# A change to a kernel

A Trainium2 kernel in raw Bass. Each change is traced through the code before it is run; then its result is given, and at the end why.

## The inputs

The reference program's inputs, by name, type and shape:

~~~text
L0_attn_x: float32 [4, 512, 128]
L0_attn_norm_w: float32 [128]
L0_attn_Wq: float32 [128, 128]
L0_attn_Wk: float32 [128, 128]
L0_attn_Wv: float32 [128, 128]
L0_attn_Wbeta: float32 [8, 128]
L0_attn_bbeta: float32 [8]
L0_attn_Wig: float32 [8, 128]
L0_attn_big: float32 [8]
L0_attn_Wog: float32 [8, 128]
L0_attn_bog: float32 [8]
L0_attn_Wout: float32 [128, 128]
L0_attn_bout: float32 [128]
L0_ffn_weight: float32 [128, 128]
L0_ffn_aux_weight1: float32 [128, 128]
L0_ffn_aux_weight2: float32 [128, 128]
L0_ffn_bias: float32 [128]
L1_attn_weight: float32 [2048, 128]
L1_ffn_router_w: float32 [128, 8]
L1_ffn_router_b: float32 [8]
L1_ffn_w1: float32 [8, 128, 512]
L1_ffn_b1: float32 [8, 512]
L1_ffn_w2: float32 [8, 512, 128]
L1_ffn_b2: float32 [8, 128]
L1_ffn_game_emb: float32 [8, 128]
L2_attn_w_qkv: float32 [128, 384]
L2_attn_wo: float32 [128, 128]
L2_attn_lambda_q1: float32 [8]
L2_attn_lambda_q2: float32 [8]
L2_attn_lambda_k1: float32 [8]
L2_attn_lambda_k2: float32 [8]
L2_attn_norm_w: float32 [16, 8]
L2_ffn_router_w: float32 [8, 128]
L2_ffn_w1: float32 [8, 128, 512]
L2_ffn_w2: float32 [8, 512, 128]
L3_attn_Wq: float32 [128, 128]
L3_attn_Wk: float32 [128, 128]
L3_attn_Wv: float32 [128, 128]
L3_attn_norm_w: float32 [8, 16]
L3_attn_Wo: float32 [128, 128]
L3_attn_bo: float32 [128]
L3_attn_diff_weight: float32 []
L3_ffn_gate_w: float32 [128, 8]
L3_ffn_w1: float32 [8, 128, 64]
L3_ffn_w2: float32 [8, 64, 128]
L3_ffn_w3: float32 [8, 128, 64]
~~~

## The kernel

This version passes the check below. Parts that the changes do not touch are left out, as marked.

~~~python
from contextlib import ExitStack
import numpy as np
import concourse.bass as bass
from concourse import mybir
F32 = mybir.dt.float32
I32 = mybir.dt.int32
U32 = mybir.dt.uint32
BF16 = mybir.dt.bfloat16
ALU = mybir.AluOpType
ACT = mybir.ActivationFunctionType
AX = mybir.AxisListType.X
P = 128
B, L, C = 4, 512, 128
NT = B * L // P
# ... lines 15 to 20 left out
NH0, DH0 = 8, 16
# ... lines 22 to 28 left out
        self.sem = ctx.enter_context(nc.semaphore(name))
# ... lines 30 to 37 left out
class Chain:
    def __init__(self, eng, signal, base=0):
        self.eng, self.counted, self.base, self.n = eng, signal, base, 0
    def link(self, ins):
        self.n += 1
        ins.then_inc(self.counted.sem, 1)
        self.eng.wait_ge(self.counted.sem, self.counted.at(self.base + self.n))
def constants():
    r = np.arange(P)
    c = {"ident": np.eye(P, dtype=np.float32)}
    c["upto"] = (r[:, None] <= r[None, :]).astype(np.float32)
    c["after"] = (r[:, None] > r[None, :]).astype(np.float32)
# ... lines 50 to 55 stand in the diff
    cos = np.tile(np.cos(ang), (1, 2 * 2 * NH0)).astype(np.float32)
    sin = np.tile(np.concatenate([-np.sin(ang), np.sin(ang)], axis=1), (1, 2 * NH0)).astype(np.float32)
    c["cos"] = cos.reshape(TB, P, 256).transpose(1, 0, 2).reshape(P, -1)
    c["sin"] = sin.reshape(TB, P, 256).transpose(1, 0, 2).reshape(P, -1)
    c["prefer"] = np.tile((E - np.arange(E)).astype(np.float32), (P, 1))
    for k, n in SLOT_TILES.items():
        m = k * NT
        cols = [128.0 * np.arange(16), (np.arange(E)[None, :] < np.arange(E)[:, None]).reshape(-1), np.arange(P),
                1.0 + np.arange(m)]
        per_row = [r[:, None], (m + 1 + np.arange(n))[None, :] * P + r[:, None]]
        c[f"fixed{k}"] = np.concatenate([everywhere(np.concatenate(cols))] + per_row + [everywhere(np.arange(n))],
                                        axis=1).astype(np.float32)
    for kind, dv, group in ((2, 8, 2), (3, 16, 1)):
        sel = np.zeros((P, group, 4, dv + 1), np.float32)
        for q in range(group):
            for j in range(4):
                at = 32 * j + 16 * q
                sel[at:at + dv + 1, q, j] = np.eye(dv + 1, dtype=np.float32)
        c[f"sel{kind}"] = sel.reshape(P, group * 4 * (dv + 1))
    return c
def build(nc, a, out, upto=12, start=0):
    with ExitStack() as ctx:
# ... lines 78 to 83 left out
        k.load()
# ... lines 85 to 88 left out
class Kernel:
    def __init__(self, nc, ctx, a, out):
# ... lines 91 to 94 left out
        sb = self.sb
# ... lines 96 to 99 left out
        self.identb = sb("identb", [P, P], BF16)
# ... lines 101 to 103 left out
        self.psum = ctx.enter_context(nc.psum_tensor("psum", [P, 8, 512], F32))
        self.banks = [self.psum[:, i, :] for i in range(8)]
# ... lines 106 to 109 left out
        names = "fresh stats moments variance root shift rows rows_act turned ready".split()
        self.norm = {n: self.semaphore_of(f"norm_{n}") for n in names}
    def sb(self, name, shape, dt=F32, ctx=None):
        return (ctx or self.ctx).enter_context(self.nc.sbuf_tensor(name, shape, dt))
# ... lines 114 to 116 left out
    def dram(self, name, shape):
        if name not in self.drams:
            self.drams[name] = self.nc.dram_tensor(name, shape, F32).ap()
        return self.drams[name]
    def semaphore_of(self, name):
        if name not in self.named:
            self.named[name] = Signal(self.nc, self.ctx, name)
        return self.named[name]
    def load(self):
        nc, a = self.nc, self.a
        loaded = [self.semaphore_of(f"loaded{b}") for b in range(B)]
        consts = self.semaphore_of("loaded_consts")
        with nc.Block() as block:
            @block.sync
            def _(sp):
                for b in range(B):
                    sp.dma_start(self.X[:, b * TB:(b + 1) * TB, :], a["x"][:, b * TB:(b + 1) * TB, :]
                                 ).then_inc(loaded[b].sem, 16)
                sp.dma_start(self.ident[:], a["ident"]).then_inc(consts.sem, 16)
                sp.dma_start(self.prefer[:], a["prefer"]).then_inc(consts.sem, 16)
            @block.scalar
            def _(act):
                act.preload_act_table(ACT.Sqrt)
            @block.vector
            def _(dve):
                for b in range(B):
                    dve.wait_ge(loaded[b].sem, 16)
                    self.moments(dve, b)
                dve.wait_ge(consts.sem, 32)
                dve.tensor_copy(self.identb[:], self.ident[:])
                self.spread_of(dve)
        self.moments_passed()
    def store(self):
        stored = self.semaphore_of("stored")
        with self.nc.Block() as block:
            @block.sync
            def _(sp):
                sp.dma_start(self.out, self.X[:]).then_inc(stored.sem, 16)
                sp.wait_ge(stored.sem, 16)
    def moments(self, dve, b):
        S = self.norm
# ... lines 158 to 163 left out
        S = self.norm
# ... lines 165 to 169 left out
        S = self.norm
# ... lines 171 to 179 left out
    def norm_rows(self, dve):
        S, rs = self.norm, self.rs
# ... lines 182 to 184 left out
        for b in range(B):
            for t in range(b * TB, (b + 1) * TB - (1 if b else 0)):
                ins = dve.tensor_scalar(self.N[:, t, :], self.X[:, t, :], self.mv[:, t, 0:1], rs[:, 2, t:t + 1],
                                        ALU.subtract, ALU.mult)
# ... lines 189 to 194 left out
    def norm_last_row(self, act, b):
        S, rs = self.norm, self.rs
        act.wait_ge(S["shift"].sem, S["shift"].at(1))
        t = (b + 1) * TB - 1
        act.activation(self.N[:, t, :], self.X[:, t, :], ACT.Identity, bias=rs[:, 3, t:t + 1], scale=rs[:, 2, t:t + 1]
                       ).then_inc(S["rows_act"].sem, 1)
    def norm_take(self, act, b):
        S = self.norm
# ... lines 203 to 211 left out
        S = self.norm
# ... lines 213 to 217 left out
        S = self.norm
# ... lines 219 to 224 left out
        S = self.norm
# ... lines 226 to 230 left out
    def ffn0(self):
        nc, a = self.nc, self.a
        wload = self.semaphore_of("ffn0_weights")
# ... lines 234 to 244 left out
        folded = self.semaphore_of("ffn0_folded")
        folds = self.semaphore_of("ffn0_folds")
        lin = self.semaphore_of("ffn0_linear")
        biased = self.semaphore_of("ffn0_biased")
        tanhed = self.semaphore_of("ffn0_tanh")
        w, banks, X = self.f0w, self.banks, self.X
        fresh = self.norm["fresh"]
        with nc.Block() as block:
# ... lines 253 to 255 left out
            def _(pe):
                def linear(b):
                    self.norm_ready(pe, b)
                    for j in range(TB):
                        t = b * TB + j
                        last = pe.matmul(banks[b][:, j * P:(j + 1) * P], self.nT[:, t * P:(t + 1) * P],
                                         self.f0wc[:], start=True, stop=True)
                    last.then_inc(lin.sem, 1)
                self.norm_turn(pe, 0)
                self.norm_turn(pe, 1)
                if first:
                    pe.wait_ge(wload.sem, 32)
                    pe.matmul(banks[4][:, 0:P], w[:, 1, :], w[:, 0, :], start=True, stop=True).then_inc(folded.sem, 1)
                    pe.wait_ge(folds.sem, 1)
                    pe.matmul(banks[5][:, 0:P], self.f0wt[:], w[:, 2, :], start=True, stop=True).then_inc(folded.sem, 1)
                    pe.wait_ge(folds.sem, 2)
                for b in range(B):
                    linear(b)
                    if b + 2 < B:
                        self.norm_turn(pe, b + 2)
            @block.vector
            def _(dve):
                self.norm_rows(dve)
                if first:
                    dve.wait_ge(folded.sem, 1)
                    dve.tensor_copy(self.f0wt[:], banks[4][:, 0:P]).then_inc(folds.sem, 1)
                    dve.wait_ge(folded.sem, 2)
                    dve.tensor_copy(self.f0wc[:], banks[5][:, 0:P]).then_inc(folds.sem, 1)
                for b in range(B):
                    dve.wait_ge(lin.sem, lin.at(b + 1))
                    dve.tensor_tensor(y[:, b * TB:(b + 1) * TB, :], banks[b][:].rearrange("p (t c) -> p t c", t=TB),
                                      self.f0bias[:].unsqueeze(1).broadcast_to([P, TB, P]),
                                      ALU.add).then_inc(biased.sem, 1)
                for b in range(B):
                    dve.wait_ge(tanhed.sem, tanhed.at(b + 1))
                    s = slice(b * TB, (b + 1) * TB)
                    dve.scalar_tensor_tensor(out=X[:, s, :], in0=y[:, s, :], scalar=0.5, in1=X[:, s, :],
                                             op0=ALU.mult, op1=ALU.add).then_inc(fresh.sem, 1)
                    if b:
                        dve.wait_ge(fresh.sem, fresh.at(b))
                        self.moments(dve, b - 1)
                dve.wait_ge(fresh.sem, fresh.at(B))
                self.moments(dve, B - 1)
                self.spread_of(dve)
            @block.scalar
            def _(act):
                self.norm_columns(act)
                act.preload_act_table(ACT.Tanh)
                for b in range(B):
                    act.wait_ge(biased.sem, biased.at(b + 1))
                    s = slice(b * TB, (b + 1) * TB)
                    act.activation(y[:, s, :], y[:, s, :], ACT.Tanh).then_inc(tanhed.sem, 1)
                act.preload_act_table(ACT.Sqrt)
# ... lines 309 to 316 left out
    def gla(self):
        nc, a, X, nT, banks, psum = self.nc, self.a, self.X, self.nT, self.banks, self.psum
        stage = ExitStack()
        def sb(name, shape, dt=F32):
            return self.sb(f"g_{name}", shape, dt, stage)
        W3 = 3 * C
        NG = 3 * NH0
        WA = sb("WA", [P, W3 + NG])
        NWC = sb("NWC", [P, 1])
        GB = sb("GB", [P, NG])
        WO = sb("WO", [P, C])
        BO = sb("BO", [P, C])
        COS = sb("COS", [P, TB * 2 * C])
        SIN = sb("SIN", [P, TB * 2 * C])
        UPTO = sb("UPTO", [P, P])
        AFTER = sb("AFTER", [P, P])
        FUT = sb("FUT", [P, L])
        FUTB = sb("FUTB", [P, L], BF16)
# ... lines 335 to 343 stand in the diff
        EM = sb("EM", [P, NT, NH0])
        GV = sb("GV", [P, NT, NH0])
# ... lines 346 to 357 stand in the diff
        A = sb("A", [P, 2, NH0 * P])
        Y1 = sb("Y1", [P, C])
        Y2 = sb("Y2", [P, C])
        YO = sb("YO", [P, 2, C])
        YT = sb("YT", [P, 2, C])
        UM = sb("UM", [P, C])
        M = sb("M", [P, B, C])
# ... lines 365 to 384 stand in the diff
                    self.norm_turn(pe, b)
                pe.wait_ge(S["weighted"].sem, 1)
                for t in range(NT):
                    self.norm_ready(pe, t // TB)
                    last = pe.matmul(banks[0][:, t * NG:(t + 1) * NG], nT[:, t * P:(t + 1) * P], WA[:, W3:W3 + NG],
                                     start=True, stop=True)
# ... lines 391 to 398 stand in the diff
                act.preload_act_table(ACT.Exp)
                act.wait_ge(S["logs"].sem, 1)
# ... lines 401 to 408 stand in the diff
                                          ACT.Exp)
                last.then_inc(S["sumexp"].sem, 1)
            @block.vector
            def _(dve):
# ... lines 413 to 419 stand in the diff
                dve.tensor_scalar(WA[:], WA[:], NWC[:, 0:1], None, ALU.mult).then_inc(S["weighted"].sem, 1)
                self.norm_rows_done(dve, B - 1)
                dve.tensor_tensor(X[:], X[:], BO[:].unsqueeze(1).broadcast_to([P, NT, C]), ALU.add)
                dve.wait_ge(S["gates"].sem, 1)
                z, az, neg = Z[:, 0], Z[:, 1], Z[:, 2]
                ch.link(dve.tensor_tensor(z, banks[0][:, 0:NT * NG].rearrange("p (t g) -> p t g", g=NG),
                                          GB[:].unsqueeze(1).broadcast_to([P, NT, NG]), ALU.add))
                ch.link(dve.tensor_scalar(neg, z, -1.0, None, ALU.mult))
# ... lines 428 to 436 stand in the diff
                                          ALU.mult))
                dve.tensor_reduce(MD[:], Z[:, 0, :, 0:NH0], AX, ALU.add)
        class Item:
            def __init__(self, c, b, off=0, first=False, last=False):
                k, self.b = (b + off) // B, (b + off) % B
                self.real = not (first and b + off < 0) and not (last and b + off >= B)
# ... lines 443 to 447 left out
        def need(eng, name, it, done):
            if not (isinstance(it.n, int) and it.n + done <= 0):
                eng.wait_ge(S[name].sem, it.n + S[name].at(done))
# ... lines 451 to 453 left out
            with eng.Fori(1, TB - 1) as c:
                for b in range(B):
                    step(c, b, False, False)
            for b in range(B):
                step(TB - 1, b, False, True)
        def per_head(ap, it, w):
# ... lines 460 to 477 stand in the diff
                    if new.real:
                        stage_tile(new)
                    if nxt.real:
                        spread(nxt)
                for b in range(3):
                    stage_tile(Item(0, b))
                spread(Item(0, 0))
                drive(pool, step)
            @block.tensor
            def _(pe):
                def early(it):
                    need(pe, "tile", it, 1)
# ... lines 490 to 504 stand in the diff
                    need(pe, "qkTc", it, 0)
                    for s in range(2):
                        last = pe.transpose(banks[3][:, s * P:(s + 1) * P], QK[:, it.b, s * P:(s + 1) * P], self.ident[:])
                    last.then_inc(S["qkT"].sem, 1)
# ... lines 509 to 518 stand in the diff
                    pe.matmul(banks[6][:, 2 * C:3 * C], QK[:, it.b, C:2 * C], VE[:, it.b, :], start=True, stop=True)
                    pe.matmul(banks[6][:, C:2 * C], QKT[:, it.p, 0:P], M[:, it.b, :], start=True, stop=True)
                    need(pe, "attn", it, 1)
                    for h in range(NH0):
                        s = slice(h * DH0, (h + 1) * DH0)
                        last = pe.matmul(banks[6][:, s], A[:, it.p, h * P:(h + 1) * P], VG[:, it.b, s],
                                         start=True, stop=True)
                    last.then_inc(S["mixed"].sem, 1)
                def turn_out(it):
                    need(pe, "yo", it, 1)
                    need(pe, "x", it, 0)
                    pe.transpose(banks[7][:, P:2 * P], YO[:, it.p, :], self.ident[:]).then_inc(S["yT"].sem, 1)
                def out(it):
                    need(pe, "yTc", it, 1)
                    pe.matmul(banks[7][:, 0:C], YT[:, it.p, :], WO[:], start=True, stop=True).then_inc(S["outp"].sem, 1)
                def step(c, b, first, last):
                    old, now, nxt, new = (Item(c, b, off, first, last) for off in (-1, 0, 1, 2))
                    sim(now)
                    if old.real:
                        turn_out(old)
                    if nxt.real:
                        turn(nxt)
                    if new.real:
                        early(new)
# ... lines 543 to 548 stand in the diff
                drive(pe, step)
                turn_out(end)
                out(end)
            @block.scalar
            def _(act):
                act.preload_act_table(ACT.Exp)
# ... lines 555 to 562 stand in the diff
                def take_y(it):
                    need(act, "yT", it, 1)
                    act.activation(YT[:, it.p, :], banks[7][:, P:2 * P], ACT.Copy).then_inc(S["yTc"].sem, 1)
                def step(c, b, first, last):
                    old, nxt, new = (Item(c, b, off, first, last) for off in (-1, 1, 2))
                    if old.real:
# ... lines 569 to 571 left out
                    if new.real:
                        decay(new)
                decay(Item(0, 0))
                decay(Item(0, 1))
# ... lines 576 to 580 left out
            def _(dve):
                def early(it):
                    need(dve, "proj", it, 1)
                    need(dve, "rot", it, 0)
                    qk = banks[0][:, 0:2 * C].rearrange("p (g i d) -> p g i d", i=2, d=DH0 // 2)
                    t2 = T2[:].rearrange("p (g i d) -> p g i d", i=2, d=DH0 // 2)
                    angles = bass.ds(it.angles, 2 * C)
                    sin = SIN[:, angles].rearrange("p (g i d) -> p g i d", i=2, d=DH0 // 2)
# ... lines 589 to 592 left out
                    v = banks[0][:, 2 * C:W3].rearrange("p (h d) -> p h d", h=NH0)
                    dve.tensor_tensor(VG[:, it.b].rearrange("p (h d) -> p h d", h=NH0), v, per_head(GV, it, DH0),
                                      ALU.mult)
                    dve.tensor_tensor(VE[:, it.b].rearrange("p (h d) -> p h d", h=NH0), v, per_head(GE, it, DH0),
                                      ALU.mult).then_inc(S["vv"].sem, 1)
                    need(dve, "rope", it, 1)
                    dve.tensor_tensor(QK[:, it.b, :], T1[:], T2[:], ALU.add).then_inc(S["rot"].sem, 1)
                def decayed(it):
                    need(dve, "sim", it, 1)
                    need(dve, "decay", it, 1)
                    dve.tensor_tensor(A[:, it.p, :], psum[:, 4:6, :].rearrange("p a n -> p (a n)"), D[:, it.b, :],
                                      ALU.mult).then_inc(S["attn"].sem, 1)
                def gated(it):
                    need(dve, "mixed", it, 1)
                    need(dve, "state", it, 0)
                    need(dve, "yo", it, 0)
                    ch = Chain(dve, S["ystep"], it.n * 2)
                    y1, y2 = Y1[:].rearrange("p (h d) -> p h d", h=NH0), Y2[:].rearrange("p (h d) -> p h d", h=NH0)
                    dve.tensor_tensor(UM[:], banks[6][:, 2 * C:3 * C], BM[:], ALU.mult)
                    ch.link(dve.tensor_tensor(y1, banks[6][:, C:2 * C].rearrange("p (h d) -> p h d", h=NH0),
                                              per_head(EF, it, DH0), ALU.mult))
                    ch.link(dve.tensor_tensor(Y2[:], banks[6][:, 0:C], Y1[:], ALU.add))
                    dve.tensor_tensor(YO[:, it.p].rearrange("p (h d) -> p h d", h=NH0), y2,
                                      per_head(SG[:, :, NH0:2 * NH0], it, DH0), ALU.mult).then_inc(S["yo"].sem, 1)
                    dve.scalar_tensor_tensor(out=M[:, it.b, :], in0=M[:, it.b, :], scalar=MD[:, bass.ds(it.tile, 1)],
                                             in1=UM[:], op0=ALU.mult, op1=ALU.add).then_inc(S["state"].sem, 1)
                def residual(it):
                    need(dve, "outp", it, 1)
                    xt = X[:, bass.ds(it.tile, 1)].rearrange("p o c -> p (o c)")
# ... lines 622 to 633 left out
                def summed(it):
                    need(dve, "x", it, 1)
# ... lines 636 to 646 left out
    def route(self, weights, counted, loaded, sync):
        nc, nT, rt, cw = self.nc, self.nT, self.rt, self.cw
        names = "scored step shifted powered".split()
        S = {n: self.semaphore_of(f"route_{n}") for n in names}
        steps_seen = []
        s3 = [P, NT, E]
        def over(col):
            return col.unsqueeze(2).broadcast_to(s3)
        with nc.Block() as block:
# ... lines 656 to 658 left out
            def _(pool):
                for s in counted:
                    if not s.start:
                        s.credit(pool)
            @block.tensor
            def _(pe):
                def scores(b):
                    self.norm_ready(pe, b)
                    for t in range(b * TB, (b + 1) * TB):
                        last = pe.matmul(self.banks[0][:, t * E:(t + 1) * E], nT[:, t * P:(t + 1) * P], weights,
                                         start=True, stop=True)
                    last.then_inc(S["scored"].sem, 1)
                self.norm_turn(pe, 0)
                self.norm_turn(pe, 1)
                pe.wait_ge(loaded.sem, 48)
                for b in range(B):
                    scores(b)
                    if b + 2 < B:
                        self.norm_turn(pe, b + 2)
            @block.scalar
            def _(act):
                self.norm_columns(act)
                act.preload_act_table(ACT.Exp)
                act.wait_ge(S["shifted"].sem, S["shifted"].at(1))
                act.activation(rt[:, 1], rt[:, 0], ACT.Exp).then_inc(S["powered"].sem, 1)
            @block.vector
            def _(dve):
                ch = Chain(dve, S["step"])
                logits = self.banks[0][:, 0:NT * E].rearrange("p (t e) -> p t e", e=E)
                v, e, best, tie, first = rt[:, 0], rt[:, 1], rt[:, 2], rt[:, 3], rt[:, 4]
                def best_of(values, into):
# ... lines 690 to 692 left out
                    ch.link(dve.tensor_tensor(tie, tie, self.prefer[:].unsqueeze(1).broadcast_to(s3), ALU.mult))
# ... lines 694 to 698 left out
                dve.tensor_tensor(v, logits, over(best[:, :, 1]), ALU.subtract).then_inc(S["shifted"].sem, 1)
# ... lines 700 to 714 left out
    def moe(self, kind):
        nc, a, X, N, nT, rt, banks = self.nc, self.a, self.X, self.N, self.nT, self.rt, self.banks
        one, K = kind == 1, kind
# ... lines 718 to 721 left out
        def sb(name, shape, dt=F32):
            return self.scratch(f"m_{name}", shape, dt, stage)
        router = sb("router", [P, E])
        fixed = sb("fixed", [P, FIXED[kind]])
        UPTO = sb("UPTO", [P, P])
# ... lines 727 to 741 left out
        PSUM = sb("PSUM", [P, M])
# ... lines 743 to 760 left out
        aux = [(router[:], f"router{kind}"), (fixed[:], f"fixed{kind}"), (UPTO[:], "upto")]
# ... lines 762 to 772 left out
        small = self.semaphore_of("moe_small")
        rows_dram = self.dram("rows", ((1 + NT) * P, C))
        y_dram = self.dram(f"y{kind}", ((1 + M + R) * P, C))
        def load(sp):
            for dst, name in aux:
                sp.dma_start(dst, a[name]).then_inc(small.sem, 16)
        fresh = self.norm["fresh"]
        names = ("chosen ranked placed spread inverted indexed experts tabled turned xt up gelu "
                 "down y chosen_t bias bias_t added mixed weighed").split()
        S = {n: self.semaphore_of(f"moe_{n}") for n in names}
        S |= {n: self.semaphore_of(f"route_{n}") for n in ("scored", "step", "shifted", "powered")}
        stored = self.semaphore_of("moe_stored")
        resident = self.semaphore_of("moe_resident")
        gathered = [self.semaphore_of(f"moe_gathered{i}") for i in range(AHEAD)]
        scattered = [self.semaphore_of(f"moe_scattered{i}") for i in range(3)]
        weights = [self.semaphore_of(f"moe_weights{i}") for i in range(DEEP)]
        back = [self.semaphore_of(f"moe_back{b}") for b in range(B)]
        w = a[f"w_{kind}"]
        at = 0
# ... lines 792 to 797 left out
        with nc.Block() as block:
            @block.sync
            def _(sp):
                load(sp)
# ... lines 802 to 810 left out
                for r in range(R):
# ... lines 812 to 814 left out
                    sp.dma_start(W[:, r % DEEP, :], w[bass.ds(e, 1), :, 0:HI].rearrange("e p n -> p (e n)")
# ... lines 816 to 825 left out
            def _(pool):
                def gather(r):
                    if r >= AHEAD:
                        pool.wait_ge(S["turned"].sem, S["turned"].at(r - AHEAD + 1))
                    pool.indirect_dma_start(XG[:, r % AHEAD, :], None, rows_dram,
                                            bass.IndirectOffsetOnAxis(ap=ROWS[:, 0, r:r + 1].bitcast(U32), axis=0)
                                            ).then_inc(gathered[r % AHEAD].sem, 16)
                def scatter(r):
                    pool.wait_ge(S["y"].sem, S["y"].at(r + 1))
                    pool.indirect_dma_start(y_dram, bass.IndirectOffsetOnAxis(ap=ROWS[:, 1, r:r + 1].bitcast(U32), axis=0),
                                            Y[:, r % 3, :], None).then_inc(scattered[r % 3].sem, 16)
                pool.wait_ge(stored.sem, stored.at(16 * (B + 1)))
                pool.wait_ge(S["indexed"].sem, S["indexed"].at(1))
                for r in range(AHEAD):
                    gather(r)
                for r in range(R):
                    scatter(r)
                    if r + AHEAD < R:
                        gather(r + AHEAD)
            @block.tensor
            def _(pe):
# ... lines 847 to 860 left out
                def down(r):
# ... lines 862 to 868 left out
                    for it in range(IT):
                        last = pe.matmul(banks[4 + r % 2][:, 0:P], H[:, r % 2, it * P:(it + 1) * P], DOWN[:, bass.ds(e, 1), it * P:(it + 1) * P].rearrange("p e n -> p (e n)"),
                                         start=(it == 0), stop=(it == IT - 1))
                    last.then_inc(S["down"].sem, 1)
                def bias(b):
# ... lines 874 to 877 left out
                    pe.matmul(banks[6 + b % 2], OHT[:], b2[:, b * L:(b + 1) * L], start=True, stop=True
                              ).then_inc(S["bias"].sem, 1)
# ... lines 880 to 897 left out
                if one:
                    pe.matmul(banks[7][:, 0:P], OH[:].rearrange("p e m -> p (e m)"), self.identb[:],
# ... lines 900 to 909 left out
                for r in range(R):
# ... lines 911 to 915 left out
                    if one and r in (2, 3, 6, 7):
                        bias((2, 3, 6, 7).index(r))
            @block.scalar
            def _(act):
                best = rt[:, 2]
                self.norm_columns(act)
                if not one:
                    act.preload_act_table(ACT.Exp)
                    act.wait_ge(S["shifted"].sem, S["shifted"].at(1))
                    act.activation(rt[:, 1], rt[:, 0], ACT.Exp)
                    act.activation(best[:, :, 1], best[:, :, 0], ACT.Exp).then_inc(S["powered"].sem, 1)
# ... lines 927 to 953 left out
            def _(dve):
# ... lines 955 to 985 left out
                if not one:
                    dve.tensor_tensor(best[:, :, 0], CS[:, 1], CS[:, 0], ALU.subtract)
                    dve.tensor_tensor(v, logits, over(CS[:, 0]), ALU.subtract).then_inc(S["shifted"].sem, 1)
# ... lines 989 to 1016 left out
                dve.tensor_scalar(RHS[:, :, 1, :], EQ[:], const["row"], None, ALU.mult).then_inc(S["placed"].sem, 1)
# ... lines 1018 to 1066 left out
                def add_bias(b):
                    t = slice(b * TB, (b + 1) * TB)
                    dve.wait_ge(S["bias"].sem, S["bias"].at(b + 1))
# ... lines 1070 to 1133 left out
    def ffn3(self):
        nc, a, X, nT, cw, banks = self.nc, self.a, self.X, self.nT, self.cw, self.banks
        rload = self.semaphore_of("f3_weights")
# ... lines 1137 to 1152 left out
        S = {n: self.semaphore_of(f"f3_{n}") for n in names}
# ... lines 1154 to 1169 left out
        with nc.Block() as block:
            @block.gpsimd
            def _(pool):
                def stage_tile(t, p, first):
                    if not first:
                        pool.wait_ge(S["proj"].sem, t + S["proj"].at(-1))
                    pool.tensor_copy(n_[:, p, :], nT[:, bass.ds(t * P, P)]).then_inc(S["tile"].sem, 1)
                for t in range(2):
                    stage_tile(t, t, True)
                with pool.Fori(1, M) as i:
                    for p in range(2):
                        stage_tile(i * 2 + p, p, False)
            @block.tensor
            def _(pe):
                def project(t, p, first=False):
# ... lines 1185 to 1189 left out
                    last.then_inc(S["proj"].sem, 1)
# ... lines 1191 to 1213 left out
            def _(act):
                act.preload_act_table(ACT.Tanh)
                def tanh(t, p):
                    act.wait_ge(S["z"].sem, t + S["z"].at(1))
                    act.activation(th[:, p, :], z[:, p, 0, :], ACT.Tanh, scale=0.5).then_inc(S["tanh"].sem, 1)
                def step(t, p, last=0):
                    if last < 2:
                        tanh(t + 1, 1 - p)
                    act.wait_ge(S["turned"].sem, t + S["turned"].at(1))
                    act.activation(hT[:, p, :], banks[4 + p], ACT.Copy).then_inc(S["hT"].sem, 1)
                tanh(0, 0)
                drive(act, step)
                act.preload_act_table(ACT.Sqrt)
            @block.vector
            def _(dve):
                def hidden(t, p, first=False):
                    dve.wait_ge(S["proj"].sem, t + S["proj"].at(1))
# ... lines 1231 to 1266 left out
    def diff_attention(self, kind):
        nc, a, X, N, nT, psum, banks = self.nc, self.a, self.X, self.N, self.nT, self.psum, self.banks
# ... lines 1269 to 1283 left out
        def sb(name, shape, dt=F32):
            return self.sb(f"{name}_{kind}", shape, dt, stage)
# ... lines 1286 to 1323 left out
        S = {n: self.semaphore_of(f"at_{n}") for n in names}
        aload = self.semaphore_of("at_load")
        written = [self.semaphore_of(f"da_written{s}") for s in range(2)]
        stacked = [self.semaphore_of(f"da_stacked{h}") for h in range(4)]
        filled = self.semaphore_of("da_filled")
        zeroed = self.semaphore_of("da_zeroed")
        fixed = self.semaphore_of("da_fixed")
        def load(sp):
            for dst, name in aux:
                sp.dma_start(dst, a[name]).then_inc(aload.sem, 16)
            sp.wait_ge(filled.sem, filled.at(1))
            for b in range(B):
                for s in range(2):
                    sp.dma_start(scratch[s, b, FIRST:].rearrange("c p t -> p c t"),
                                 FIX[:, s].unsqueeze(1).broadcast_to([P, 8 - FIRST, L])).then_inc(fixed.sem, 16)
# ... lines 1339 to 1386 left out
        with nc.Block() as block:
            @block.sync
            def _(sp):
                done = ("qk_high", "qk_mid", "qk_low")
                load(sp)
                for b in range(B):
                    for s in range(2):
                        for part, at in copies[s]:
                            sp.wait_ge(S[done[part]].sem, S[done[part]].at(2 * b + s + 1))
                            step = at[1] - at[0] if len(at) > 1 else 1
                            sp.dma_start(scratch[s, b, at[0]:at[-1] + 1:step].rearrange("c p t -> p c t"),
                                         PART[:, s, part].unsqueeze(1).broadcast_to([P, len(at), L])
                                         ).then_inc(written[s].sem, 16)
                    if b == 0:
                        sp.wait_ge(fixed.sem, fixed.at(32 * B))
                    for s in range(2):
                        sp.wait_ge(written[s].sem, written[s].at(16 * len(copies[s]) * (b + 1)))
                    for h in range(2):
# ... lines 1405 to 1409 left out
                        half = slice(4 * h, 4 * h + 4)
# ... lines 1411 to 1417 left out
            def _(pe):
# ... lines 1419 to 1434 left out
                def peak(n, i):
                    qt, jp = divmod(i, 2)
                    if n % (per_b // 2) == 0 and i == 0:
                        b, h = divmod(2 * n // per_b, 2)
                        half = stacked[b % 2 * 2 + h]
                        pe.wait_ge(half.sem, half.at(16 * 2 * slots * (b // 2 + 1)))
# ... lines 1441 to 1534 left out
            def _(act):
                def high(b, s, src):
                    act.wait_ge(S["qk_proj"].sem, S["qk_proj"].at(2 * b + s + 1))
                    if b:
                        act.wait_ge(written[s].sem, written[s].at(16 * len(copies[s]) * b))
# ... lines 1540 to 1577 left out
                if kind == 2:
                    act.wait_ge(S["lam_dot"].sem, S["lam_dot"].at(1))
                    act.activation(LD[:], LD[:], ACT.Exp).then_inc(S["lam_dot"].sem, 1)
                for s in range(2):
                    act.wait_ge(written[s].sem, written[s].at(16 * len(copies[s])))
                act.wait_ge(fixed.sem, fixed.at(32 * B))
                for h in range(2):
                    if h == 1:
                        act.wait_ge(stacked[0].sem, stacked[0].at(16 * 2 * slots))
                    for j in range(slots):
                        to, half = slice(j * width, (j + 1) * width), slice(4 * h, 4 * h + 4)
                        src = scratch[1, 0].rearrange("c (d k g) t -> k (c d) g t", k=slots, g=8)[j, :, half, :]
                        act.dma_start(KM[to, 0, half, j % half_slots, :], src).then_inc(stacked[h].sem, 16)
# ... lines 1591 to 1752 left out
        for half in stacked:
# ... lines 1754 to 1763 left out
    def attention1(self):
        nc, a, X, N, nT, psum, banks = self.nc, self.a, self.X, self.N, self.nT, self.psum, self.banks
# ... lines 1766 to 1770 left out
        def sb(name, shape, dt=F32):
            return self.sb(f"{name}_1", shape, dt, stage)
# ... lines 1773 to 1784 left out
        S = {n: self.semaphore_of(f"at_{n}") for n in names}
        aload = self.semaphore_of("at_load")
        written = [self.semaphore_of(f"da_written{s}") for s in range(2)]
        stacked = [self.semaphore_of(f"da_stacked{h}") for h in range(4)]
        def load(sp):
            sp.dma_start(ORDER[:], a["order1"]).then_inc(aload.sem, 16)
            sp.dma_start(WL[:].rearrange("p h c -> p (h c)"), a["wl1"]).then_inc(aload.sem, 16)
# ... lines 1792 to 1809 left out
        with nc.Block() as block:
            @block.sync
            def _(sp):
                done = ("qk_high", "qk_mid", "qk_low")
                load(sp)
                for b in range(B):
                    for part in range(3):
                        sp.wait_ge(S[done[part]].sem, S[done[part]].at(b + 1))
                        for s in range(2):
                            for which, at in copies[s]:
                                if which == part:
                                    step = at[1] - at[0] if len(at) > 1 else 1
                                    sp.dma_start(scratch[s, b, at[0]:at[-1] + 1:step].rearrange("c p t -> p c t"),
                                                 PART[:, part].unsqueeze(1).broadcast_to([P, len(at), L])
                                                 ).then_inc(written[s].sem, 16)
                    for s in range(2):
                        sp.wait_ge(written[s].sem, written[s].at(16 * len(copies[s]) * (b + 1)))
# ... lines 1827 to 1836 left out
            def _(pe):
# ... lines 1838 to 1849 left out
                def score(n, i):
                    kt, j = divmod(i, slots)
                    b, g = divmod(n, per_b)
                    if i == 0 and g % 4 == 0:
                        half = stacked[b % 2 * 2 + g // 4]
                        pe.wait_ge(half.sem, half.at(16 * 2 * slots * (b // 2 + 1)))
# ... lines 1856 to 1901 left out
            def _(act):
                def high(b, src):
                    act.wait_ge(S["qk_proj"].sem, S["qk_proj"].at(b + 1))
                    if b:
                        for s in range(2):
                            act.wait_ge(written[s].sem, written[s].at(16 * len(copies[s]) * b))
# ... lines 1908 to 1929 left out
                for s in range(2):
                    act.wait_ge(written[s].sem, written[s].at(16 * len(copies[s])))
# ... lines 1932 to 1945 left out
            def _(dve):
                def rest(b, src):
# ... lines 1948 to 1950 left out
                    dve.tensor_tensor(REST[:], src, PART[:, 0, :], ALU.subtract).then_inc(S["qk_rest"].sem, 1)
# ... lines 1952 to 1995 left out
            def _(pool):
                for b in range(B):
                    pool.wait_ge(S["qk_mid"].sem, S["qk_mid"].at(b + 1))
                    if b:
                        for s in range(2):
                            pool.wait_ge(written[s].sem, written[s].at(16 * len(copies[s]) * b))
                    pool.tensor_tensor(PART[:, 2, :], REST[:], PART[:, 1, :], ALU.subtract
                                       ).then_inc(S["qk_low"].sem, 1)
# ... lines 2004 to 2015 left out
        for half in stacked:
            half.passed(16 * 2 * slots * B // 2)
        stage.close()
    def attention_out(self, kind, ON, NW, WO, MIX, BO, EX):
        nc, X, banks = self.nc, self.X, self.banks
        fresh = self.norm["fresh"]
        step, sqrt_in, sqrt_out, ready, proj, turned, taken = (
            self.semaphore_of(f"out_{n}") for n in "step sqrt_in sqrt_out ready proj turned taken".split())
# ... lines 2024 to 2030 left out
        with nc.Block() as block:
            @block.vector
            def _(dve):
# ... lines 2034 to 2056 left out
                for b in range(B):
                    dve.wait_ge(proj.sem, proj.at(b + 1))
# ... lines 2059 to 2074 left out
            def _(act):
                act.wait_ge(sqrt_in.sem, sqrt_in.at(1))
                act.activation(RM[:, 2, :], RM[:, 1, :], ACT.Sqrt).then_inc(sqrt_out.sem, 1)
                if kind == 3:
                    for b in range(B):
                        act.wait_ge(turned.sem, turned.at(b + 1))
                        act.activation(ONT[:, b * L:(b + 1) * L], banks[b], ACT.Copy).then_inc(taken.sem, 1)
            @block.tensor
            def _(pe):
                if kind == 3:
                    for b in range(B):
                        pe.wait_ge(ready.sem, ready.at(b + 1))
                        for j in range(TB):
                            last = pe.transpose(banks[b][:, j * P:(j + 1) * P], ON[:, b * TB + j, :], self.ident[:])
                        last.then_inc(turned.sem, 1)
                for b in range(B):
                    src = taken if kind == 3 else ready
                    pe.wait_ge(src.sem, src.at(b + 1))
                    for j in range(TB):
                        last = pe.matmul(banks[4 + b][:, j * P:(j + 1) * P], ONT[:, b * L + j * P:b * L + (j + 1) * P],
                                         WO[:], start=True, stop=True)
                    last.then_inc(proj.sem, 1)
# ... lines 2097 to 2151 left out
def kernel(**inputs):
# ... lines 2153 to 2155 left out
    arrays = {f"in_{name}_dram": x for name, x in layout(inputs).items()}
# ... lines 2157 to 2162 left out
~~~

## The check

Each version is built for the chip and then run in the instruction-level simulator with its race detector on. The run must end, and the outputs must be finite and agree with the reference within bounds. A version can fail by a data race, a semaphore race, a deadlock, NaN or inf, wrong values, a read of memory that it has not written, or a refusal by the build. The simulator fills memory that was never written with NaN and refuses most reads of bytes that still belong to an earlier tile.

## Change 1, to the kernel above

~~~diff
--- before.py
+++ after.py
@@ -50,6 +50,9 @@
     c["future"] = np.tile(np.where(r[:, None] > r[None, :], np.float32(NEG), np.float32(0)), (1, 4))
     c["headmask"] = (r[:, None] // DH0 == np.arange(NH0)[None, :]).astype(np.float32)
     c["blockmask"] = (r[:, None] // DH0 == r[None, :] // DH0).astype(np.float32)
+    c["parity"] = (r[:, None] // DH0 % 2 == np.arange(2)[None, :]).astype(np.float32)
+    of_head = (np.arange(3 * NH0)[:, None] % NH0 == np.arange(NH0)[None, :]).astype(np.float32)
+    c["headrows"] = np.repeat(of_head, P, axis=1)
     half = DH0 // 2
     inv = (1.0 / 10000.0 ** (np.arange(half, dtype=np.float32) / half)).astype(np.float32)
     ang = np.arange(L, dtype=np.float32)[:, None] * inv[None, :]
@@ -335,9 +338,16 @@
         HM = sb("HM", [P, NH0])
         BM = sb("BM", [P, P])
         ONES = sb("ONES", [P, P])
-        MINUS = sb("MINUS", [P, P])
+        PAR = sb("PAR", [P, 2])
+        HR = sb("HR", [3 * NH0, NH0 * P])
+        HRB = sb("HRB", [3 * NH0, NH0, P], BF16)
+        NCUM = sb("NCUM", [P, NT, NH0])
+        CR = sb("CR", [P, 2, P])
+        CP = sb("CP", [P, 3, P], BF16)
+        CT = sb("CT", [3 * NH0, NT, P], BF16)
         Z = sb("Z", [P, 4, NT, NG])
-        LS = sb("LS", [P, NT, NG])
+        LS = sb("LS", [P, NT, 2 * NH0])
+        LF = sb("LF", [P, NT * NH0])
         SG = sb("SG", [P, NT, 2 * NH0])
         EF = sb("EF", [P, NT, NH0])
         EE = sb("EE", [P, NT, NH0])
@@ -346,12 +356,11 @@
         GE = sb("GE", [P, NT, NH0])
         MD = sb("MD", [P, NT])
         HS = sb("HS", [P, 2, P])
-        CU = sb("CU", [P, 2, NH0, P])
         T1 = sb("T1", [P, 2 * C])
         T2 = sb("T2", [P, 2 * C])
         QK = sb("QK", [P, B, 2 * C])
         QKT = sb("QKT", [P, 2, 2 * C])
-        QX = sb("QX", [P, 2, NH0, P])
+        QX = sb("QX", [P, 2, 2, P])
         VG = sb("VG", [P, B, C])
         VE = sb("VE", [P, B, C])
         D = sb("D", [P, B, NH0 * P])
@@ -365,20 +374,29 @@
         loaded = self.semaphore_of("gla_load")
         arrays = [(WA, "gla_w"), (NWC, "gla_nw"), (GB, "gla_gb"), (WO, "gla_wo"), (BO, "gla_bo"), (COS, "cos"),
                   (SIN, "sin"), (UPTO, "upto"), (AFTER, "after"), (FUT, "future"), (HM, "headmask"),
-                  (BM, "blockmask")]
+                  (BM, "blockmask"), (PAR, "parity"), (HR, "headrows")]
+        cum_dram = nc.dram_tensor("cum_parts", (NT * NH0, 3, P), BF16).ap()
+        written = self.semaphore_of("gla_cum_written")
+        landed = self.semaphore_of("gla_cum_landed")
         def load(sp):
             for dst, name in arrays:
                 sp.dma_start(dst[:], a[name]).then_inc(loaded.sem, 16)
-        names = "weighted gates logs exps sums sumexp step".split()
-        loop_names = ("tile cumul expand proj expo decay rot vv qkT qkTc "
+        names = "weighted gates logs exps sums sumexp step cumstep split headrows".split()
+        loop_names = ("tile expand proj expo decay rot vv qkT qkTc "
                  "sim attn mixed yo state yT yTc outp x rope ystep").split()
         S = {n: self.semaphore_of(f"gla_{n}") for n in names + loop_names}
         with nc.Block() as block:
-            block.sync(load)
+            @block.sync
+            def _(sp):
+                load(sp)
+                sp.wait_ge(S["split"].sem, 1)
+                sp.dma_start(cum_dram, CP[:]).then_inc(written.sem, 16)
             @block.gpsimd
             def _(pool):
                 for n in loop_names:
                     S[n].credit(pool)
+                pool.wait_ge(loaded.sem, 16 * len(arrays))
+                pool.tensor_copy(HRB[:].rearrange("r h t -> r (h t)"), HR[:]).then_inc(S["headrows"].sem, 1)
             @block.tensor
             def _(pe):
                 for b in range(B):
@@ -391,8 +409,8 @@
                 last.then_inc(S["gates"].sem, 1)
                 pe.wait_ge(S["logs"].sem, 2)
                 for n, m in enumerate((UPTO, AFTER, ONES)):
-                    last = pe.matmul(banks[1 + n][:, 0:NT * NH0], m[:], LS[:, :, 0:NH0], start=True, stop=True)
-                last.then_inc(S["sums"].sem, 1)
+                    last = pe.matmul(banks[1 + n][:, 0:NT * NH0], m[:], LF[:], start=True, stop=True)
+                pe.matmul(banks[4][:, 0:P], LF[:], UPTO[:], start=True, stop=True).then_inc(S["sums"].sem, 1)
             @block.scalar
             def _(act):
                 self.norm_columns(act)
@@ -401,8 +419,8 @@
                 act.activation(Z[:, 3], Z[:, 1], ACT.Exp, scale=-1.0).then_inc(S["exps"].sem, 1)
                 act.wait_ge(S["exps"].sem, 1)
                 act.activation(Z[:, 3], Z[:, 3], ACT.Ln, bias=1.0).then_inc(S["exps"].sem, 1)
-                act.wait_ge(S["logs"].sem, 2)
-                act.activation(SG[:], LS[:, :, NH0:NG], ACT.Exp)
+                act.wait_ge(S["logs"].sem, 3)
+                act.activation(SG[:], LS[:], ACT.Exp)
                 act.wait_ge(S["sums"].sem, 1)
                 for n, e in enumerate((EF, EE, EM)):
                     last = act.activation(e[:], banks[1 + n][:, 0:NT * NH0].rearrange("p (t h) -> p t h", h=NH0),
@@ -413,7 +431,6 @@
                 ch = Chain(dve, S["step"])
                 self.norm_rows(dve)
                 dve.memset(ONES[:], 1.0)
-                dve.memset(MINUS[:], -1.0)
                 dve.memset(M[:], 0.0)
                 dve.wait_ge(loaded.sem, 16 * len(arrays))
                 dve.tensor_copy(FUTB[:], FUT[:])
@@ -428,9 +445,18 @@
                 dve.tensor_tensor(az, z, neg, ALU.max).then_inc(S["logs"].sem, 1)
                 ch.link(dve.tensor_scalar(neg, neg, 0.0, None, ALU.max))
                 dve.wait_ge(S["exps"].sem, 2)
-                dve.scalar_tensor_tensor(out=LS[:], in0=neg, scalar=-1.0, in1=Z[:, 3], op0=ALU.mult,
+                dve.scalar_tensor_tensor(out=LF[:].rearrange("p (t h) -> p t h", h=NH0), in0=neg[:, :, 0:NH0], scalar=-1.0,
+                                         in1=Z[:, 3, :, 0:NH0], op0=ALU.mult, op1=ALU.subtract).then_inc(S["logs"].sem, 1)
+                dve.scalar_tensor_tensor(out=LS[:], in0=neg[:, :, NH0:NG], scalar=-1.0, in1=Z[:, 3, :, NH0:NG], op0=ALU.mult,
                                          op1=ALU.subtract).then_inc(S["logs"].sem, 1)
+                dve.wait_ge(S["sums"].sem, 1)
+                parts = Chain(dve, S["cumstep"])
+                parts.link(dve.tensor_copy(CP[:, 0], banks[4][:, 0:P]))
+                parts.link(dve.tensor_tensor(CR[:, 0], banks[4][:, 0:P], CP[:, 0], ALU.subtract))
+                parts.link(dve.tensor_copy(CP[:, 1], CR[:, 0]))
+                dve.tensor_tensor(CP[:, 2], CR[:, 0], CP[:, 1], ALU.subtract).then_inc(S["split"].sem, 1)
                 dve.wait_ge(S["sumexp"].sem, 1)
+                dve.tensor_scalar(NCUM[:].rearrange("p t h -> p (t h)"), banks[1][:, 0:NT * NH0], -1.0, None, ALU.mult)
                 ch.link(dve.tensor_scalar(GV[:], SG[:, :, 0:NH0], DH0 ** -0.5, None, ALU.mult))
                 dve.tensor_tensor(GE[:], GV[:], EE[:], ALU.mult)
                 ch.link(dve.tensor_tensor(Z[:, 0, :, 0:NH0], EM[:], HM[:].unsqueeze(1).broadcast_to([P, NT, NH0]),
@@ -460,18 +486,21 @@
             return ap[:, bass.ds(it.tile, 1)].rearrange("p o h -> p (o h)").unsqueeze(2).broadcast_to([P, NH0, w])
         end = Item(TB - 1, B - 1)
         with nc.Block() as block:
+            @block.sync
+            def _(sp):
+                sp.wait_ge(written.sem, 16)
+                for part in range(3):
+                    sp.dma_start(CT[part * NH0:(part + 1) * NH0],
+                                 cum_dram.rearrange("(n h) k t -> k h n t", h=NH0)[part]).then_inc(landed.sem, 16)
             @block.gpsimd
             def _(pool):
                 def stage_tile(it):
                     need(pool, "proj", it, -1)
                     pool.tensor_copy(HS[:, it.p, :], nT[:, bass.ds(it.column, P)]).then_inc(S["tile"].sem, 1)
-                    need(pool, "expo", it, -1)
-                    pool.tensor_tensor(CU[:, it.p], UPTO[:].unsqueeze(1).broadcast_to([P, NH0, P]),
-                                       per_head(LS[:, :, 0:NH0], it, P), ALU.mult).then_inc(S["cumul"].sem, 1)
                 def spread(it):
                     need(pool, "qkTc", it, 1)
-                    pool.tensor_tensor(QX[:, it.p], QKT[:, it.p, 0:P].unsqueeze(1).broadcast_to([P, NH0, P]),
-                                       HM[:].unsqueeze(2).broadcast_to([P, NH0, P]), ALU.mult
+                    pool.tensor_tensor(QX[:, it.p], QKT[:, it.p, 0:P].unsqueeze(1).broadcast_to([P, 2, P]),
+                                       PAR[:].unsqueeze(2).broadcast_to([P, 2, P]), ALU.mult
                                        ).then_inc(S["expand"].sem, 1)
                 def step(c, b, first, last):
                     nxt, new = (Item(c, b, off, first, last) for off in (1, 3))
@@ -490,15 +519,13 @@
                     need(pe, "vv", it, 0)
                     pe.matmul(banks[0][:, 0:W3], HS[:, it.p, :], WA[:, 0:W3], start=True, stop=True
                               ).then_inc(S["proj"].sem, 1)
-                    need(pe, "cumul", it, 1)
                     need(pe, "decay", it, 0)
                     for s in range(2):
-                        h4 = CU[:, it.p, 4 * s:4 * s + 4, :].rearrange("p h t -> p (h t)")
-                        pe.matmul(banks[1 + s], ONES[:], h4, start=True, stop=False)
+                        pe.matmul(banks[1 + s], self.identb[:], FUTB[:], start=True, stop=False)
                         for h in range(4):
-                            pe.matmul(banks[1 + s][:, h * P:(h + 1) * P], CU[:, it.p, 4 * s + h, :], MINUS[:],
-                                      start=False, stop=False)
-                        last = pe.matmul(banks[1 + s], self.identb[:], FUTB[:], start=False, stop=True)
+                            last = pe.matmul(banks[1 + s][:, h * P:(h + 1) * P], HRB[:, 4 * s + h, :],
+                                             CT[:, bass.ds(it.tile, 1), :].rearrange("r o t -> r (o t)"),
+                                             start=False, stop=h == 3)
                     last.then_inc(S["expo"].sem, 1)
                 def turn(it):
                     need(pe, "rot", it, 1)
@@ -509,10 +536,10 @@
                 def sim(it):
                     need(pe, "expand", it, 1)
                     need(pe, "attn", it, 0)
-                    for s in range(2):
-                        last = pe.matmul(banks[4 + s], QKT[:, it.p, P:2 * P],
-                                         QX[:, it.p, 4 * s:4 * s + 4, :].rearrange("p h t -> p (h t)"),
-                                         start=True, stop=True)
+                    for h in (0, 4, 2, 6, 1, 5, 3, 7):
+                        two = slice(32 * (h // 2), 32 * (h // 2) + 32)
+                        last = pe.matmul(banks[4 + h // 4][:, h % 4 * P:(h % 4 + 1) * P], QKT[two, it.p, P:2 * P],
+                                         QX[two, it.p, h % 2, :], start=True, stop=True)
                     last.then_inc(S["sim"].sem, 1)
                 def mixed(it):
                     need(pe, "state", it, 0)
@@ -543,6 +570,7 @@
                     if old.real:
                         out(old)
                     mixed(now)
+                pe.wait_ge(landed.sem, 48)
                 early(Item(0, 0))
                 early(Item(0, 1))
                 turn(Item(0, 0))
@@ -555,8 +583,10 @@
                 def decay(it):
                     need(act, "expo", it, 1)
                     need(act, "attn", it, -3)
-                    act.activation(D[:, it.b, :], psum[:, 1:3, :].rearrange("p a n -> p (a n)"), ACT.Exp
-                                   ).then_inc(S["decay"].sem, 1)
+                    for h in range(NH0):
+                        last = act.activation(D[:, it.b, h * P:(h + 1) * P], banks[1 + h // 4][:, h % 4 * P:(h % 4 + 1) * P],
+                                              ACT.Exp, bias=NCUM[:, bass.ds(it.tile, 1), h].rearrange("p o -> p o"))
+                    last.then_inc(S["decay"].sem, 1)
                 def take_qk(it):
                     need(act, "qkT", it, 1)
                     act.activation(QKT[:, it.p, :], banks[3][:, 0:2 * P], ACT.Copy).then_inc(S["qkTc"].sem, 1)
~~~

### Trace

**1. Hunks in order.**
- Constants: adds `parity` [128, 2] and `headrows` [24, 1024].
- Buffers: `MINUS` and `CU` go. `PAR`, `HR`, `HRB`, `NCUM`, `CR`, `CP`, `CT`, `LF` come. `LS` narrows to 16 columns, `QX` to [P, 2, 2, P].
- Load: 14 arrays, DRAM `cum_parts` (128, 3, 128) bf16, semaphores `written`, `landed`, `cumstep`, `split`, `headrows`; `cumul` goes. SP stores `CP`; Pool casts `HR` to `HRB`.
- PE, first block: the sums read `LF`; a new matmul writes bank 4 and carries `sums`.
- ACT: `SG` waits for `logs` 3.
- DVE: memset of `MINUS` goes; `LF` and `LS` written separately; bank 4 split into `CP`; `NCUM` from bank 1.
- Second block: SP loads `CT`; Pool loses the `CU` product and its `expo` wait; `spread` uses `PAR`.
- PE `early`: banks 1 and 2 from `identb`/`FUTB` and `HRB`/`CT`; the `cumul` wait goes.
- PE `sim`: eight 32-row matmuls into banks 4 and 5; PE waits for `landed` 48.
- ACT `decay`: eight activations with bias `NCUM`.

**2. Counts in the first block.** NT = 16, NH0 = 8, so NT·NH0 = 128. `logs` rises only on DVE: `az` 1, `LF` 2, `LS` 3. PE waits for 2 and reads `LF`; ACT waits for 3 and reads `LS`. `sums` sits on the bank 4 matmul, the last of four. The Trainium skill, "PSUM — Partial Sum Buffer", states that matmuls complete in program order, so banks 1 to 3 are done too. `loaded` is awaited at `16 * len(arrays)` = 224 by Pool and DVE. All counts match.

**3. PSUM in the first block.** Do ACT and DVE meet on a bank? After `sums`, ACT reads banks 1 to 3 and DVE reads bank 4. The `NCUM` read of bank 1 follows `dve.wait_ge(S["sumexp"].sem, 1)`, raised by the last ACT read. That closes it. Which banks `norm_turn` uses is left out.

**4. The split.** Each of the first three instructions is linked, so every read of `CP[:, 0]`, `CR[:, 0]` and `CP[:, 1]` follows a wait. The subtract has one PSUM input. `split` comes from the fourth, and SP waits for it before reading `CP[:]`. `CR[:, 1]` is never touched. Bank 4 holds `LF.T @ UPTO`: row (n, h), column t, the sum of log f up to t.

**5. DRAM round trip.** The store raises `written` by 16; the second block waits for 16 before loading. `"(n h) k t -> k h n t"` at `[part]` gives [8, 16, 128], the shape of `CT[8*part:8*part+8]`. Both sides are bf16, so no cast on the SP queue. Three loads give 48, and PE waits for the full 48.

**6. `HRB` and `NCUM` across blocks.** No printed line waits for `headrows`, and `NCUM` carries no increment. Both are written in the first block and read in the second. The passing code hands `LS` to Pool over the same boundary with no wait before Pool's first read, so the boundary itself orders it; what `Block` emits there is not printed. No fault can be shown here.

**7. Values of the decay.** For s = 0: `start=True` writes all 512 columns of bank 1 with `FUTB`, then four K = 24 matmuls add. `HRB[:, h, :]` has ones in rows h, h+8, h+16, so each output row gets the three parts summed, cum[h, t]. The bias `NCUM[k, tile, h]` is −cum[k, h] from `UPTO.T @ LF`. The exponent cum[t] − cum[k] + mask equals the old `ONES`/`MINUS` result. All operands start at partition 0, one row tile. The moving operand and the bias now take a loop-dependent offset; the Trainium skill does not say that the build refuses either.

**8. Removed waits.** `need(pool, "expo", it, -1)` and `need(pe, "cumul", it, 1)` guarded only `CU`. `HS` keeps `proj` and `tile`. Banks 1 and 2 keep `need(pe, "decay", it, 0)` and `need(act, "expo", it, 1)`, with `decay` on the last of eight activations, which write disjoint slices of `D`.

**9. Values of `sim`.** Head h lies on partitions 16h to 16h+15, inside `two`. `PAR[:, h % 2]` zeroes the other head of the pair. Both operands start at the same partition, and the columns match the old layout (bank h // 4, slot h % 4). With proper ordering the numbers would be right.

**10. Row tiles of `sim`.** The loop by hand:

| order | h | partitions | bank | columns |
|---|---|---|---|---|
| 1 | 0 | 0–31 | 4 | 0–127 |
| 2 | 4 | 64–95 | 5 | 0–127 |
| 3 | 2 | 32–63 | 4 | 256–383 |
| 4 | 6 | 96–127 | 5 | 256–383 |
| 5 | 1 | 0–31 | 4 | 128–255 |
| 6 | 5 | 64–95 | 5 | 128–255 |
| 7 | 3 | 32–63 | 4 | 384–511 |
| 8 | 7 | 96–127 | 5 | 384–511 |

The Trainium skill, "TensorE: Matmul & The Clock Gate", states that the operands' start partition picks the row tile, and that K = 32 matmuls in distinct row tiles run concurrently, starting a few nanoseconds apart. Matmuls 1 to 4 occupy four distinct row tiles.

**11. Is bank 4 shared by two row tiles at once?** Matmul 1 (row tile 0) and matmul 3 (row tile 32) both write bank 4 on all 128 partitions, since the stationary operand has 128 columns. Matmuls 2 and 4 do the same on bank 5. The Trainium skill, "PSUM — Partial Sum Buffer", states that different row tiles must not access one bank at the same time, that software has to synchronise them, and that the collision is measured from four fp32 columns up; these write 128. Disjoint columns do not help, as the guard is by bank and quadrant.

Does the interleaving close it? Matmul 2 uses a third row tile, so it does not hold matmul 3 until matmul 1 completes. In-order start and end do not exclude overlap. The only waits, `need(pe, "expand", it, 1)` and `need(pe, "attn", it, 0)`, precede the loop, and only `last` carries an increment. Nothing separates 1 from 3, 3 from 5, or 5 from 7.

**12. Trips.** The pattern does not depend on `it`: the first `sim` (c = 0, b = 0), a middle one inside `Fori` and the last (c = 3, b = 3) issue the same eight matmuls. The `start=True` flags clear only bits, and no group accumulates there, so the flags add no fault.

**13. Space.** `CU` frees 8 KiB, `QX` 6 KiB and `MINUS` 0.5 KiB per partition; the additions come to about 13 KiB, so there is no real growth.

**14. Weighing.** The first block and the DRAM round trip close on printed waits. A build refusal of the loop-dependent operands of step 7 would come earlier but rests on no stated rule. The row-tile overlap of step 11 stands on every trip, from the first `sim`. The forecast is a PSUM bank conflict between matmuls for h = 0 and h = 2 on bank 4, counted as a data race; a pass would need the detector to treat queue order on TensorE as sufficient across row tiles.

Verdict before the run: it fails with a data race (chance of passing: 30 in 100).

### Result

The version failed with a data race.

~~~text
PsumBankConflict: PSUM bank conflict (core 0): PE WRITE(psum) and the earlier PE WRITE(psum) both use PSUM bank 4, partitions 0-31, and nothing orders them: the earlier instruction is PE instruction #95 and engine PE is only synchronized with PE instructions through #94. PSUM collision: two Tensor Engine matmuls from different row tiles (stationary operands at SBUF partitions 0 and 32, tiling mode 32x128) write the same PSUM bank quadrant (partitions 0-127 and 0-127) without ordering. The PE array runs different row tiles of one tiling mode concurrently; on trn2 this is NRT error 1004 (PSUM_COLLISION) at 4 or more fp32 columns per matmul and silently wrong sums at 1-2 columns.
Prior Instruction I-634 :  PE Matmult wait:S[gla_expand]>=2 out=[dt.float32@psum_set+2048:[[4096, 128], [1, 128]]] in=[dt.float32@g_QX_set:[[512, 32], [1, 128]], dt.float32@g_QKT_set+128:[[512, 32], [1, 128]]] start_tensor_calc=True stop_tensor_calc=True tile_size=(32, 128) tile_position=(0, 0) 
Current Instruction I-636 :  PE Matmult out=[dt.float32@psum_set+2304:[[4096, 128], [1, 128]]] in=[dt.float32@g_QX_set+16384:[[512, 32], [1, 128]], dt.float32@g_QKT_set+16512:[[512, 32], [1, 128]]] start_tensor_calc=True stop_tensor_calc=True tile_size=(32, 128) tile_position=(32, 0) 
~~~

## Trying a fix

Step 11 found it: current I-636 is h = 2 (row tile 32), prior I-634 is h = 0 (row tile 0), both on bank 4. Bank 5 repeats it with 64 and 96. Each bank needs one row tile: 64-row halves supply that without new semaphores.

~~~diff
--- before.py
+++ after.py
@@ -51,5 +51,5 @@
     c["headmask"] = (r[:, None] // DH0 == np.arange(NH0)[None, :]).astype(np.float32)
     c["blockmask"] = (r[:, None] // DH0 == r[None, :] // DH0).astype(np.float32)
-    c["parity"] = (r[:, None] // DH0 % 2 == np.arange(2)[None, :]).astype(np.float32)
+    c["parity"] = (r[:, None] // DH0 % 4 == np.arange(4)[None, :]).astype(np.float32)
     of_head = (np.arange(3 * NH0)[:, None] % NH0 == np.arange(NH0)[None, :]).astype(np.float32)
     c["headrows"] = np.repeat(of_head, P, axis=1)
@@ -339,5 +339,5 @@
         BM = sb("BM", [P, P])
         ONES = sb("ONES", [P, P])
-        PAR = sb("PAR", [P, 2])
+        PAR = sb("PAR", [P, 4])
         HR = sb("HR", [3 * NH0, NH0 * P])
         HRB = sb("HRB", [3 * NH0, NH0, P], BF16)
@@ -361,5 +361,5 @@
         QK = sb("QK", [P, B, 2 * C])
         QKT = sb("QKT", [P, 2, 2 * C])
-        QX = sb("QX", [P, 2, 2, P])
+        QX = sb("QX", [P, 2, 4, P])
         VG = sb("VG", [P, B, C])
         VE = sb("VE", [P, B, C])
@@ -500,6 +500,6 @@
                 def spread(it):
                     need(pool, "qkTc", it, 1)
-                    pool.tensor_tensor(QX[:, it.p], QKT[:, it.p, 0:P].unsqueeze(1).broadcast_to([P, 2, P]),
-                                       PAR[:].unsqueeze(2).broadcast_to([P, 2, P]), ALU.mult
+                    pool.tensor_tensor(QX[:, it.p], QKT[:, it.p, 0:P].unsqueeze(1).broadcast_to([P, 4, P]),
+                                       PAR[:].unsqueeze(2).broadcast_to([P, 4, P]), ALU.mult
                                        ).then_inc(S["expand"].sem, 1)
                 def step(c, b, first, last):
@@ -537,8 +537,8 @@
                     need(pe, "expand", it, 1)
                     need(pe, "attn", it, 0)
-                    for h in (0, 4, 2, 6, 1, 5, 3, 7):
-                        two = slice(32 * (h // 2), 32 * (h // 2) + 32)
-                        last = pe.matmul(banks[4 + h // 4][:, h % 4 * P:(h % 4 + 1) * P], QKT[two, it.p, P:2 * P],
-                                         QX[two, it.p, h % 2, :], start=True, stop=True)
+                    for s in range(2):
+                        four = slice(64 * s, 64 * s + 64)
+                        last = pe.matmul(banks[4 + s], QKT[four, it.p, P:2 * P],
+                                         QX[four, it.p].rearrange("p h t -> p (h t)"), start=True, stop=True)
                     last.then_inc(S["sim"].sem, 1)
                 def mixed(it):
~~~

Rows 0 to 63 hold heads 0 to 3 and write only bank 4; rows 64 to 127 hold heads 4 to 7 and write only bank 5. Masking modulo 4 keeps the column layout. QX grows by 2 KiB, about 0.2 KiB below the passing version's total. The left-out layout must take the wider parity array. The main risk is a later fault hidden so far, in the decay path or across the loop. Chance of passing: 84 in 100.

The patched version passed the check.

The pass confirms that one row tile per bank clears the conflict, and that the wider mask and `QX` give right values in the simulator; the patched version was not run on a chip. It cures the fault. It gives up the 32-row tiles for 64-row ones, and `QX` saves 4 KiB, not 6. The name `parity` no longer fits a mask modulo 4. That the left-out `layout` takes the wider array was a guess.

## Why change 1 failed

The deciding rule is in the page cited in step 11: different row tiles may not access one bank at once, and software must order them. The kernel before the change contracted over all 128 partitions, with one matmul per bank, so no two row tiles existed in `sim`.

A chip would be harmed: the message and that page both give error 1004 from 4 fp32 columns up, and these matmuls write 128 (not run on a chip).

The trace in hindsight. Steps 10 and 11 decided it: the table's rows for h = 0 and h = 2 are the two instructions of the message.

The doubt of steps 7 and 14 is settled: the build accepted the loop-dependent `CT` operand and `NCUM` bias, since the version ran, and the pass bears out their values.

Step 6 rested on a guess about the unprinted `Block` boundary, and step 3 left the banks of `norm_turn` open. The patched version keeps those lines, which clears them for the simulator only. Step 8 lets the `decay` increment on the last of eight activations stand for all; the patched version keeps that too. The bank 5 overlap named in step 11 is not in the message; the patch removes it.

To carry over. When a change cuts a matmul's operands into partition slices, list each matmul's start partition and PSUM bank. Two different row tiles of one tiling mode writing the same bank and quadrant need a semaphore wait or an explicit drain between them, or separate banks; interleaving the issue order and using disjoint columns do not separate them.
